# A change to a kernel

A Trainium2 kernel in Tile. Each change is traced through the code before it is run; then its result is given, and at the end why.

## The inputs

From the reference program:

~~~python
kernel_name = 'mk_conv_preact_d2_conv_nhwc192_62bd21'
~~~

The reference program's inputs, by name, type and shape:

~~~text
x: float32 [8, 56, 56, 192]
L0_conv_p_w: float32 [576, 192]
L0_conv_p_b: float32 [576]
L0_conv_q_w: float32 [576, 192]
L0_conv_q_b: float32 [576]
L0_conv_v_w: float32 [576, 192]
L0_conv_v_b: float32 [576]
L0_conv_o_w: float32 [192, 576]
L0_conv_o_b: float32 [192]
L0_conv_slope: float32 [1, 576]
L0_conv_t1_w0: float32 [32, 1]
L0_conv_t1_b0: float32 [32]
L0_conv_t1_ws: float32 [3, 32, 32]
L0_conv_t1_bs: float32 [3, 32]
L0_conv_t1_wo: float32 [576, 32]
L0_conv_t1_bo: float32 [576]
L0_conv_t2_w0: float32 [32, 1]
L0_conv_t2_b0: float32 [32]
L0_conv_t2_ws: float32 [3, 32, 32]
L0_conv_t2_bs: float32 [3, 32]
L0_conv_t2_wo: float32 [576, 32]
L0_conv_t2_bo: float32 [576]
L1_conv_W_in: float32 [768, 192]
L1_conv_conv_w: float32 [384, 1, 3, 3]
L1_conv_conv_b: float32 [384]
L1_conv_x_proj_weight: float32 [8, 44, 384]
L1_conv_dt_projs_weight: float32 [8, 384, 12]
L1_conv_dt_projs_bias: float32 [8, 384]
L1_conv_A_logs: float32 [3072, 16]
L1_conv_Ds: float32 [3072]
L1_conv_ln_w: float32 [384]
L1_conv_ln_b: float32 [384]
L1_conv_W_out: float32 [192, 384]
~~~

## The kernel

This version passes the check below. Parts that the changes do not touch are left out, as marked.

~~~python
from contextlib import ExitStack
import numpy as np
import concourse.bacc as bacc
import concourse.bass as bass
import concourse.tile as tile
from concourse import mybir
from concourse._compat import with_exitstack
from concourse.bass_utils import run_bass_kernel_spmd
from concourse.masks import make_identity
F32 = mybir.dt.float32
AF = mybir.ActivationFunctionType
ALU = mybir.AluOpType
PSUM = bass.MemoryType.PSUM
DRAM = bass.MemoryType.DRAM
IN_TURN = mybir.DependencyInfo(mybir.DependencyClass.Sync, mybir.DependencyReason.DATA)
HW = 56
L = HW * HW
C = 192
CP = 96
NT = 7
T = L // NT
RT = T // HW
D1 = 576
DC = 72
NCH = D1 // DC
LAGS = 2 * HW - 1
RPE = 32
LAMBDA = 0.95
DI = 384
NB = DI // 128
K = 8
N = 16
HN = N // 2
R = 12
XR = 64
W = 127
NG = -(-L // (4 * W))
DIRS = {
# ... lines 39 to 48 left out
def conv_kernel(ctx: ExitStack, tc: tile.TileContext, a: dict, out: bass.AP):
    nc = tc.nc
    B = out.shape[0]
    const = ctx.enter_context(tc.tile_pool(name="const", bufs=1))
    small = ctx.enter_context(tc.tile_pool(name="small", bufs=2))
    dram = ctx.enter_context(tc.tile_pool(name="dram", bufs=1, space=DRAM))
    def load(name, pool=const):
        t = pool.tile(list(a[name].shape), F32, name=name, tag=name)
        nc.sync.dma_start(t, a[name])
        return t
    ident = const.tile([128, 128], F32, name="ident")
    make_identity(nc, ident)
    gmat = load("gmat")
    eps = const.tile([128, 1], F32, name="eps")
    nc.vector.memset(eps, 1e-5)
    gstat = const.tile([CP, B, 2, 2], F32, name="gstat")
    x1d = [dram.tile([CP, 2, L], F32, name=f"x1d{b}") for b in range(B)]
    def group_stats(src, mean, rstd, ps_pool, tag):
        st = small.tile([CP, 2, NT, 6], F32, name="gst")
        mv = small.tile([CP, 2, 2], F32, name="gmv")
# ... lines 69 to 72 left out
        pm = ps_pool.tile([CP, 2], F32, name="pm", tag=tag)
        nc.tensor.matmul(pm, gmat, mv[:, :, 0], start=True, stop=True)
        nc.vector.tensor_copy(mean, pm)
        dv = small.tile([CP, 2], F32, name="gdv")
# ... lines 77 to 79 left out
        pv = ps_pool.tile([CP, 2], F32, name="pv", tag=tag)
        nc.tensor.matmul(pv, gmat, dv, start=True, stop=True)
        sd = small.tile([CP, 2], F32, name="gsd")
        nc.scalar.activation(sd, pv, AF.Sqrt, bias=eps[:CP])
        nc.vector.reciprocal(rstd, sd)
    with ExitStack() as l0:
        w0 = l0.enter_context(tc.tile_pool(name="w0", bufs=1))
        big = l0.enter_context(tc.tile_pool(name="big", bufs=1))
        two = l0.enter_context(tc.tile_pool(name="two", bufs=2))
        ps = l0.enter_context(tc.tile_pool(name="ps", bufs=2, space=PSUM))
        po_pool = l0.enter_context(tc.tile_pool(name="po", bufs=1, space=PSUM))
        wq, wv, wp, wo = (load(n, w0) for n in ("q_wT", "v_wT", "p_wT", "o_wT"))
        qb, vb, pb = (load(n, w0) for n in ("q_b", "v_b", "p_b"))
        ob = load("o_b", w0)
        ad = dram.tile([2, D1, LAGS], F32, name="ad")
        td = dram.tile([2, HW, D1, HW], F32, name="td")
        with tc.tile_pool(name="rpe", bufs=1) as rp:
# ... lines 97 to 100 left out
            zero = rp.tile([DC, HW - 1], F32, name="zero")
            nc.vector.memset(zero, 0.0)
            decay = rp.tile([DC, NCH, LAGS], F32, name="decay")
# ... lines 104 to 114 left out
            for ax, t in enumerate(("t1", "t2")):
                m = {n: load(f"{t}_{n}", rp) for n in ("w0", "b0", "ws", "bs", "wo", "bo")}
                r = rp.tile([RPE, LAGS], F32, name="r0", bufs=2)
                nc.scalar.activation(r, lags, AF.Relu, bias=m["b0"], scale=m["w0"])
                for i in range(3):
                    pr = ps.tile([RPE, LAGS], F32, name="pr", tag="proj")
                    nc.tensor.matmul(pr, m["ws"][:, i, :], r, start=True, stop=True)
                    r = rp.tile([RPE, LAGS], F32, name="r0", bufs=2)
                    nc.scalar.activation(r, pr, AF.Relu, bias=m["bs"][:, i : i + 1])
                am = rp.tile([DC, NCH, LAGS], F32, name="am", bufs=2)
                for ch in range(NCH):
                    pa = ps.tile([DC, LAGS], F32, name="pa", tag="proj")
# ... lines 127 to 136 left out
        lh = [big.tile([120, DC, HW], F32, name=f"lh{i}") for i in range(2)]
        rh = [big.tile([120, DC, HW], F32, name=f"rh{i}") for i in range(2)]
        for t in lh + rh:
            nc.gpsimd.memset(t[32:64], 0.0)
        for b in range(B):
            acc = big.tile([CP, 2, L], F32, name="acc")
            for c in range(2):
                nc.sync.dma_start(acc[:, c, :], a["x"][b, c])
            mean = small.tile([CP, 2], F32, name="mean0")
            rstd = small.tile([CP, 2], F32, name="rstd0")
            group_stats(acc, mean, rstd, ps, "proj")
            xn = big.tile([CP, 2, L], F32, name="xn")
# ... lines 149 to 153 left out
            def project(w, bias, ch, t, name):
                pp = ps.tile([DC, T], F32, name="pp", tag="proj")
# ... lines 156 to 163 left out
                s = two.tile([DC, T], F32, name=name)
                nc.scalar.activation(s, pp, AF.Silu, bias=bias[:, ch : ch + 1])
                return s
            for ch in range(NCH):
# ... lines 168 to 170 left out
                qv = two.tile([DC, L], F32, name="qv")
# ... lines 172 to 175 left out
                for g in range(8):
                    pt = ps.tile([HW, 7, DC], F32, name="pt", tag="turn")
# ... lines 178 to 185 left out
                for g in range(8):
                    pt = ps.tile([HW, 7, DC], F32, name="pt", tag="turn")
# ... lines 188 to 192 left out
                o = big.tile([HW, DC, HW], F32, name="o")
                for g in range(DC // 9):
                    pz = ps.tile([HW, 9, HW], F32, name="pz", tag="toep")
                    for i in range(9):
                        d = g * 9 + i
                        nc.tensor.matmul(pz[:, i, :], lt[:, d, :], rt[:, d, :], start=True, stop=True)
                    if g % 2:
                        nc.vector.tensor_copy(o[:, g * 9 : g * 9 + 9, :], pz)
                    else:
                        nc.scalar.copy(o[:, g * 9 : g * 9 + 9, :], pz)
                for t in range(NT):
                    p = project(wp, pb, ch, t, "p")
                    pt = ps.tile([DC, T], F32, name="pt", tag="turn")
                    for i in range(RT):
                        nc.tensor.transpose(
                            pt[:, i * HW : (i + 1) * HW], o[:, :, t * RT + i], ident[:HW, :HW]
                        )
                    g = two.tile([DC, T], F32, name="g")
                    nc.vector.tensor_mul(g, p, pt)
                    po = po_pool.tile([CP, 2, 512], F32, name="po")
                    for c in range(2):
                        nc.tensor.matmul(
                            po[:, c, :T], wo[:, ch, c * CP : (c + 1) * CP], g, start=True, stop=True
                        )
                    sl_ = slice(t * T, (t + 1) * T)
                    nc.vector.tensor_add(acc[:, :, sl_], acc[:, :, sl_], po[:, :, :T])
            group_stats(acc, gstat[:, b, :, 0], gstat[:, b, :, 1], ps, "proj")
            nc.sync.dma_start(x1d[b], acc)
    w1 = ctx.enter_context(tc.tile_pool(name="w1", bufs=1))
    cw, cb, lnw, lnb, pxb = (load(n, w1) for n in ("conv_w", "conv_b", "ln_w", "ln_b", "px_bias"))
    diag = load("diag", w1)
    an = load("A_logs", w1)
    anf = an.rearrange("p k d n -> p (k d n)")
    nc.scalar.activation(anf, anf, AF.Exp)
    nc.vector.tensor_scalar(anf, anf, -1.0, None, ALU.mult)
    ds = load("Ds", w1)
    dsum = w1.tile([128, NB], F32, name="dsum")
    nc.vector.tensor_reduce(
        dsum, ds.rearrange("p k d -> p d k"), mybir.AxisListType.X, ALU.add
    )
    xod = [[dram.tile([128, NB, L], F32, name=f"xo{b}_{o}") for o in range(3)] for b in range(B)]
    xcd = [dram.tile([128, NB, L], F32, name=f"xc{b}") for b in range(B)]
    ytd = [dram.tile([K, L, DI], F32, name=f"yt{b}") for b in range(B)]
    def halves(t):
        return t.rearrange("p d (h w) -> p d h w", w=HW)
    for b in range(B):
        def normed(pool, t):
            x1 = pool.tile([CP, 2, T], F32, name="x1")
            nc.sync.dma_start(x1, x1d[b][:, :, t * T : (t + 1) * T])
            xn = pool.tile([CP, 2, T], F32, name="x1n")
            for c in range(2):
                nc.vector.tensor_scalar(
                    xn[:, c], x1[:, c], gstat[:, b, c, 0:1], gstat[:, b, c, 1:2], ALU.subtract, ALU.mult
                )
            return x1, xn
        with ExitStack() as st:
            one = st.enter_context(tc.tile_pool(name="prep1", bufs=1))
            pre = st.enter_context(tc.tile_pool(name="prep", bufs=2))
            pm = st.enter_context(tc.tile_pool(name="pp", bufs=4, space=PSUM))
            win = one.tile([CP, 2, 2 * DI], F32, name="win")
            nc.sync.dma_start(win, a["W_inT"])
            xp = [one.tile([128, HW + 2, HW + 2], F32, name=f"xp{d}") for d in range(NB)]
            dg = one.tile([128, NB, 9, 128], F32, name="dg")
            for d in range(NB):
                for edge in (xp[d][:, 0, :], xp[d][:, HW + 1, :], xp[d][:, :, 0], xp[d][:, :, HW + 1]):
                    nc.gpsimd.memset(edge, 0.0)
                for j in range(9):
                    nc.vector.tensor_scalar(
                        dg[:, d, j, :], ident, cw[:, d, j : j + 1], None, ALU.mult
                    )
            for t in range(NT):
                _, xn = normed(pre, t)
                for d in range(NB):
                    pp = pm.tile([128, T], F32, name="pp")
# ... lines 267 to 274 left out
            xc = one.tile([128, NB, L], F32, name="xc")
            xcv = xc.rearrange("p d (h w) -> p d h w", w=HW)
            for t in range(NT):
                for d in range(NB):
                    pc = pm.tile([128, RT, HW], F32, name="pc", tag="pp")
# ... lines 280 to 295 left out
                for o in range(2):
                    xo = pre.tile([128, NB, T], F32, name=f"xo{o}")
                    for par in range(2):
# ... lines 299 to 302 left out
                        if o:
                            nc.gpsimd.tensor_copy(dst, src)
                        else:
                            nc.vector.tensor_copy(dst, src)
                    nc.sync.dma_start(xod[b][o][:, :, t * T : (t + 1) * T], xo)
            xct = xcv.rearrange("p d h w -> p d w h")
            for t in range(NT):
                xo = pre.tile([128, NB, T], F32, name="xo2", tag="xo0")
                for par in range(2):
                    src = xct[:, :, t * RT + par : (t + 1) * RT : 2, :]
                    dst = halves(xo)[:, :, par::2, :]
                    if par:
                        nc.gpsimd.tensor_copy(dst, src[:, :, :, ::-1])
                    else:
                        nc.vector.tensor_copy(dst, src)
                nc.sync.dma_start(xod[b][2][:, :, t * T : (t + 1) * T], xo)
        with ExitStack() as st:
            one = st.enter_context(tc.tile_pool(name="scan1", bufs=1))
            pre = st.enter_context(tc.tile_pool(name="front", bufs=2))
            blk = st.enter_context(tc.tile_pool(name="blk", bufs=5))
            hp = st.enter_context(tc.tile_pool(name="hp", bufs=4))
            cbp = st.enter_context(tc.tile_pool(name="cbp", bufs=3))
            cdp = st.enter_context(tc.tile_pool(name="cdp", bufs=3, space=DRAM))
            pb = st.enter_context(tc.tile_pool(name="pb", bufs=3, space=PSUM))
            pmisc = st.enter_context(tc.tile_pool(name="pmisc", bufs=1, space=PSUM))
            pyp = st.enter_context(tc.tile_pool(name="pyp", bufs=1, space=PSUM))
            das = [one.tile([128, 2, HN, W + 1], F32, name=f"da{i}") for i in range(4)]
            for t in das:
                nc.gpsimd.memset(t[:, :, :, 0], 0.0)
            yps = pyp.tile([W, 2, 2, 128], F32, name="yps")
            st.enter_context(tc.manual_schedule())
            weights = {}
            class Group:
                def __init__(self, k, g):
                    self.k, self.g = k, g
                    self.place, self.o, self.rev = DIRS[k]
                    self.nch = 4 if g < L // (4 * W) else 1
                    self.n = self.nch * W
                    u0 = g * 4 * W
                    self.m = min(self.n, L - u0)
                    self.p0 = L - u0 - self.m if self.rev else u0
                    self.ns = (self.nch + 1) // 2
                    self.ncs = self.nch // self.ns
                    self.w2 = self.ncs * W
                    self.cb, self.dut, self.bd = [], [], []
                    self.tag = "" if self.nch > 1 else "_last"
                def load(self):
                    if self.g == 0:
                        xpw = pre.tile([128, NB, XR], F32, name="xpw")
                        nc.sync.dma_start(xpw, a["x_proj"][:, :, self.k, :])
                        dtw = pre.tile([R + 1, DI], F32, name="dtw")
                        nc.sync.dma_start(dtw, a["dt_w"][:, self.k, :])
                        weights[self.k] = xpw, dtw
                    n, m = self.n, self.m
                    self.xs = pre.tile([128, NB, n], F32, name="xs", tag="xs" + self.tag)
                    lo = n - m if self.rev else 0
                    if m < n:
                        z = slice(0, n - m) if self.rev else slice(m, n)
                        nc.gpsimd.memset(self.xs[:, :, z], 0.0)
                    nc.sync.dma_start(
                        self.xs[:, :, lo : lo + m], xod[b][self.o][:, :, self.p0 : self.p0 + m]
                    )
                def project(self, d):
                    if d == 0:
                        self.px = pmisc.tile([XR, 512], F32, name="px", tag="misc")
                    nc.tensor.matmul(
                        self.px[:, : self.n],
                        weights[self.k][0][:, d],
                        self.xs[:, d],
                        start=(d == 0),
                        stop=(d == NB - 1),
                    )
                def projected(self):
                    self.pxs = pre.tile([XR, self.n], F32, name="pxs", tag="pxs" + self.tag)
                    src = self.px[:, : self.n]
                    if self.rev:
                        src = src[:, ::-1]
                    nc.scalar.activation(self.pxs, src, AF.Identity, bias=pxb)
                def to_dram(self):
                    self.cd = cdp.tile([2, N, 2 * W], F32, name="cd")
                    for s in range(self.ns):
                        nc.sync.dma_start(
                            self.cd[s, :, : self.w2], self.pxs[48 : 48 + N, s * self.w2 : (s + 1) * self.w2]
                        )
                def broadcast(self, s):
                    cbt = cbp.tile([128, N, 2 * W], F32, name="cbt")
                    nc.sync.dma_start(
                        cbt[:, :, : self.w2],
                        self.cd[s : s + 1, :, : self.w2].to_broadcast([128, N, self.w2]),
                    )
                    self.cb.append(cbt)
                def steps(self, d):
                    if d == 0:
                        self.delta = pre.tile([128, NB, self.n], F32, name="delta", tag="delta" + self.tag)
                    self.pd = pmisc.tile([128, 512], F32, name="pd", tag="misc")
                    nc.tensor.matmul(
                        self.pd[:, : self.n],
                        weights[self.k][1][:, d * 128 : (d + 1) * 128],
                        self.pxs[0 : R + 1],
                        start=True,
                        stop=True,
                    )
                def stepped(self, d):
                    nc.scalar.copy(self.delta[:, d], self.pd[:, : self.n])
                def softplus(self):
                    v = self.delta.rearrange("p d l -> p (d l)")
                    nc.scalar.activation(v, v, AF.Softplus)
                def all_steps(self):
                    self.delta = pre.tile([128, NB, self.n], F32, name="delta", tag="delta" + self.tag)
                    self.pd = pmisc.tile([128, 512], F32, name="pd", tag="misc")
                    for d in range(NB):
                        nc.tensor.matmul(
                            self.pd[:, d * self.n : (d + 1) * self.n],
                            weights[self.k][1][:, d * 128 : (d + 1) * 128],
                            self.pxs[0 : R + 1],
                            start=True,
                            stop=True,
                        )
                def all_stepped(self):
                    nc.scalar.activation(
                        self.delta.rearrange("p d l -> p (d l)"), self.pd[:, : NB * self.n], AF.Softplus
                    )
                def product(self, c):
                    part = slice(c * W, (c + 1) * W)
                    xs = self.xs[:, :, ::-1] if self.rev else self.xs
                    self.du = pre.tile([128, NB, W], F32, name="du")
                    nc.gpsimd.tensor_mul(self.du, self.delta[:, :, part], xs[:, :, part])
                def turn(self, c):
                    self.pt = pmisc.tile([W, 512], F32, name="pt", tag="misc")
                    for d in range(NB):
                        nc.tensor.transpose(self.pt[:, d * 128 : (d + 1) * 128], self.du[:, d], ident)
                    nc.tensor.transpose(
                        self.pt[:, DI : DI + XR], self.pxs[:, c * W : (c + 1) * W], ident[:XR, :XR]
                    )
                def turned(self, c):
                    dut = blk.tile([W, DI], F32, name="dut")
                    nc.scalar.copy(dut, self.pt[:, :DI])
                    self.dut.append(dut)
                def diagonal(self, c):
                    bd = blk.tile([W, N, 64], F32, name="bd")
                    nc.vector.tensor_tensor(
                        bd,
                        diag[:W].rearrange("p (o j) -> p o j", o=1).to_broadcast([W, N, 64]),
                        self.pt[:, DI + 32 : DI + 32 + N]
                        .rearrange("p (n o) -> p n o", o=1)
                        .to_broadcast([W, N, 64]),
                        ALU.mult,
                    )
                    self.bd.append(bd)
                def plan(self, at):
                    f = self.first
                    if self.nch == 1:
                        for d in range(NB):
                            at("PE", f - 23, self.project, d)
                        at("ACT", f - 22, self.projected)
                        at("SP", f - 22, self.to_dram)
                        at("PE", f - 21, self.all_steps)
                        at("ACT", f - 20, self.all_stepped)
                        start = f - 19
                    else:
                        for d in range(NB):
                            at("PE", f - 22 + d, self.project, d)
                            at("PE", f - 18 + 2 * d, self.steps, d)
                            at("ACT", f - 17 + 2 * d, self.stepped, d)
                        at("ACT", f - 19, self.projected)
                        at("SP", f - 19, self.to_dram)
                        at("ACT", f - 12, self.softplus)
                        start = f - 10
                    for c in range(self.nch):
                        at("POOL", start + 2 * c - 1, self.product, c)
                        at("PE", start + 2 * c, self.turn, c)
                        at("ACT", start + 2 * c + 1, self.turned, c)
                        at("DVE", start + 2 * c + 2, self.diagonal, c)
            def states(half):
                return slice(half * HN, half * HN + HN)
            class Pair:
                def __init__(self, G, s, d, i):
                    self.G, self.s, self.d, self.i = G, s, d, i
                    self.ended = [None, None]
                def exps(self, half):
                    G = self.G
                    da = das[2 * (self.i % 2) + half]
                    src = G.delta[:, self.d, self.s * 2 * W : self.s * 2 * W + G.w2]
                    for n in range(HN):
                        col = half * HN + n
                        yield nc.scalar.activation(
                            da[:, : G.ncs, n, 1:],
                            src.rearrange("p (c t) -> p c t", t=W),
                            AF.Exp,
                            scale=an[:, G.k, self.d, col : col + 1],
                        )
                def summed(self):
                    G = self.G
                    if self.d == 0:
                        G.yt = pre.tile([W, 2, DI], F32, name="yt")
                    nc.scalar.copy(
                        G.yt[:, : G.ncs, self.d * 128 : (self.d + 1) * 128], yps[:, self.i % 2, : G.ncs]
                    )
                def store(self):
                    G = self.G
                    for c in range(G.ncs):
                        u = (self.s * 2 + c) * W
                        r = min(W, G.m - u)
                        first = G.g * 4 * W + u
                        nc.sync.dma_start(ytd[b][G.place, first : first + r, :], G.yt[:r, c])
            class Unit:
                def __init__(self, P, c, half):
                    self.P, self.c, self.half = P, c, half
                def products(self, r):
                    P = self.P
                    dut, bd = P.G.dut[2 * P.s + self.c], P.G.bd[2 * P.s + self.c]
                    nr = min(64, W - 64 * r)
                    for q in range(2):
                        n0 = self.half * HN + 4 * q
                        part = slice(64 * r, 64 * r + nr)
                        mm = nc.tensor.matmul(
                            self.bx[:, 4 * q : 4 * q + 4, 1 + 64 * r : 1 + 64 * r + nr],
                            dut[part, P.d * 128 : (P.d + 1) * 128],
                            bd[part, n0 : n0 + 4, :nr],
                            start=True,
                            stop=True,
                        )
                        if r:
                            tc.add_manual_dep(mm.ins, self.slot, IN_TURN, reason="bank")
                        else:
                            self.last = mm.ins.name
                def low(self):
                    self.bx = pb.tile([128, HN, W + 1], F32, name="bx")
                    self.products(0)
                def before(self):
                    P = self.P
                    if self.c:
                        prev = P.ended[self.half][:, :, W]
                    else:
                        prev = P.carry[:, P.d, states(self.half)]
                    slot = nc.scalar.copy(self.bx[:, :, 0], prev)
                    tc.add_manual_dep(slot.ins, self.last, IN_TURN, reason="bank")
                    self.slot = slot.ins.name
                def high(self):
                    self.products(1)
                def scan(self):
                    P = self.P
                    self.h = hp.tile([128, HN, W + 1], F32, name="h")
                    nc.vector.tensor_tensor_scan(
                        self.h.rearrange("p n t -> p (n t)"),
                        das[2 * (P.i % 2) + self.half][:, self.c].rearrange("p n t -> p (n t)"),
                        self.bx.rearrange("p n t -> p (n t)"),
                        0.0,
                        ALU.mult,
                        ALU.add,
                    )
                    P.ended[self.half] = self.h
                def keep(self):
                    P = self.P
                    nc.scalar.copy(P.carry[:, P.d, states(self.half)], self.h[:, :, W])
                def times_c(self):
                    P, G = self.P, self.P.G
                    self.hc = hp.tile([128, HN, W], F32, name="hc")
                    nc.gpsimd.tensor_tensor(
                        self.hc,
                        self.h[:, :, 1:],
                        G.cb[P.s][:, states(self.half), self.c * W : (self.c + 1) * W],
                        ALU.mult,
                    )
                def sums(self):
                    for n in range(HN):
                        nc.tensor.matmul(
                            yps[:, self.P.i % 2, self.c],
                            lhsT=self.hc[:, n],
                            rhs=ident,
                            start=(self.half == 0 and self.c == 0 and n == 0),
                            stop=(self.half == 1 and n == HN - 1),
                            is_transpose=True,
                            skip_group_check=True,
                        )
            groups = [Group(k, g) for k in DIRS for g in range(NG)]
            pairs, units, cb_uses = [], [], []
            for G in groups:
                G.first = len(units)
                for s in range(G.ns):
                    for d in range(NB):
                        P = Pair(G, s, d, len(pairs))
                        P.first = len(units)
                        pairs.append(P)
                        units += [Unit(P, c, half) for c in range(G.ncs) for half in range(2)]
                    cb_uses.append((G, s, len(units)))
            plan = {}
            def at(engine, step, call, *args):
                plan.setdefault((engine, step), []).append((call, args))
            def do(engine, step):
                calls = plan.pop((engine, step), [])
                for call, args in calls:
                    call(*args)
                return len(calls)
            for i, G in enumerate(groups):
                G.plan(at)
                at("SP", max(G.first - 34, -25), G.load)
            for i, (G, s, _) in enumerate(cb_uses):
                free = cb_uses[i - 3][2] + 2 if i >= 3 else -99
                at("SP", max(G.first + 12 * s - 15, free), G.broadcast, s)
            for step in range(-25, -2):
                for engine in ("DVE", "PE", "ACT", "SP", "POOL"):
                    do(engine, step)
            exps = [(P, half, e) for P in pairs for half in range(2) for e in [P.exps(half)]]
            left = HN
            credit = 0.0
            def may_exp(t):
                if not exps:
                    return False
                P, half, _ = exps[0]
                if P.i >= 2:
                    Q = pairs[P.i - 2]
                    if t <= Q.first + 2 * Q.G.ncs - 2 + half:
                        return False
                return True
            def must_exp(t):
                if not exps:
                    return False
                P, half, _ = exps[0]
                return t >= P.first + half - 1
            def one_exp():
                nonlocal left
                next(exps[0][2])
                left -= 1
                if left == 0:
                    exps.pop(0)
                    left = HN
            def unit(t):
                return units[t] if 0 <= t < len(units) else None
            carry = None
            store = None
            for t in range(-2, len(units) + 6):
                credit = min(credit, 0.0) + 2.4
                if (U := unit(t + 1)) is not None:
                    if U.P.G.g == 0 and t + 1 == U.P.G.first:
                        carry = one.tile([128, NB, N], F32, name="carry", bufs=2)
                        nc.gpsimd.memset(carry, 0.0)
                    U.P.carry = carry
                if (U := unit(t + 2)) is not None:
                    U.low()
                if (U := unit(t + 1)) is not None:
                    U.before()
                    U.high()
                    credit -= 0.1
                if (U := unit(t - 1)) is not None and U.c == U.P.G.ncs - 1 and U.P.G.g < NG - 1:
                    U.keep()
                    credit -= 0.1
                if store is not None:
                    store.store()
                    store = None
                if (U := unit(t - 4)) is not None and U.half and U.c == U.P.G.ncs - 1:
                    U.P.summed()
                    credit -= 0.35
                    if U.P.d == NB - 1:
                        store = U.P
                if (U := unit(t - 3)) is not None:
                    U.sums()
                n = do("ACT", t)
                credit -= 0.5 * n
                while must_exp(t):
                    one_exp()
                    credit -= 0.4
                do("DVE", t)
                if (U := unit(t)) is not None:
                    U.scan()
                do("PE", t)
                if (U := unit(t - 1)) is not None:
                    U.times_c()
                do("POOL", t)
                do("SP", t)
                while credit > 0.2 and may_exp(t):
                    one_exp()
                    credit -= 0.4
            assert not (plan or exps or store)
        with ExitStack() as st:
            one = st.enter_context(tc.tile_pool(name="ln1", bufs=1))
            wk = st.enter_context(tc.tile_pool(name="ln", bufs=2))
            pm = st.enter_context(tc.tile_pool(name="lnp", bufs=2, space=PSUM))
            py = st.enter_context(tc.tile_pool(name="lny", bufs=2, space=PSUM))
            win = one.tile([CP, 2, 2 * DI], F32, name="win")
            nc.sync.dma_start(win, a["W_inT"])
            wout = one.tile([128, NB, C], F32, name="wout")
            nc.sync.dma_start(wout, a["W_outT"])
            ones = one.tile([128, 128], F32, name="ones")
            nc.vector.memset(ones, 1.0 / DI)
            for t in range(NT):
                pos = slice(t * T, (t + 1) * T)
                x1, xn = normed(wk, t)
                xc = wk.tile([128, NB, T], F32, name="xc")
                nc.sync.dma_start(xc, xcd[b][:, :, pos])
                ysum = py.tile([128, NB, 512], F32, name="ysum", tag="py")
                yv = ysum[:, :, :T].rearrange("p d (h w) -> p d h w", w=HW)
                for h0 in (0, 1, 4, 5):
                    yk = wk.tile([2 * HW, K, DI], F32, name="yk", bufs=3)
                    h = t * RT + h0
                    for place, o, rev in DIRS.values():
                        if o == 2:
                            continue
                        eng = nc.scalar if rev else nc.sync
                        for i in range(2):
                            at = (HW - 3 - h if rev else h) + 2 * i
                            eng.dma_start(
                                yk[i * HW : (i + 1) * HW, place], ytd[b][place, at * HW : (at + 1) * HW]
                            )
                    for rev in range(2):
# ... lines 708 to 738 left out
                y = wk.tile([128, NB, T], F32, name="y")
# ... lines 740 to 743 left out
                p1 = pm.tile([128, T], F32, name="p1", tag="pm")
                for d in range(NB):
                    nc.tensor.matmul(p1, ones, y[:, d], start=(d == 0), stop=(d == NB - 1))
                yc = wk.tile([128, NB, T], F32, name="yc")
                for d in range(NB):
                    nc.vector.tensor_sub(yc[:, d], y[:, d], p1)
                sq = wk.tile([128, NB, T], F32, name="sq")
                nc.scalar.activation(sq, yc, AF.Square)
                p2 = pm.tile([128, T], F32, name="p2", tag="pm")
                for d in range(NB):
                    nc.tensor.matmul(p2, ones, sq[:, d], start=(d == 0), stop=(d == NB - 1))
                rs = wk.tile([128, T], F32, name="rs")
                nc.scalar.activation(rs, p2, AF.Sqrt, bias=eps)
                nc.vector.reciprocal(rs, rs)
                pz = py.tile([128, NB, 512], F32, name="pz", tag="py")
# ... lines 759 to 767 left out
                sz = wk.tile([128, NB, T], F32, name="sz", tag="sq")
# ... lines 769 to 775 left out
                po = py.tile([128, NB, 512], F32, name="po", tag="py")
# ... lines 777 to 787 left out
def _laid_out(i):
    def t(v):
        return np.ascontiguousarray(np.asarray(v, np.float32))
    def split(v, p):
        v = np.asarray(v, np.float32)
        return t(np.swapaxes(v.reshape(-1, p, *v.shape[1:]), 0, 1))
    a = {}
    x = np.asarray(i["x"], np.float32)
    a["x"] = t(x.reshape(x.shape[0], L, 2, CP).transpose(0, 2, 3, 1))
    for n in "qvp":
        a[f"{n}_wT"] = split(np.asarray(i[f"L0_conv_{n}_w"]).T, CP)
        a[f"{n}_b"] = split(i[f"L0_conv_{n}_b"], DC)
    a["o_wT"] = split(np.asarray(i["L0_conv_o_w"]).T, DC)
    a["o_b"] = split(i["L0_conv_o_b"], CP)
    a["slope"] = split(np.asarray(i["L0_conv_slope"])[0], DC)
    for n in ("t1", "t2"):
        p = f"L0_conv_{n}_"
        a[f"{n}_w0"] = t(i[p + "w0"])
        a[f"{n}_b0"] = t(np.asarray(i[p + "b0"])[:, None])
        a[f"{n}_ws"] = t(np.asarray(i[p + "ws"]).transpose(2, 0, 1))
        a[f"{n}_bs"] = t(np.asarray(i[p + "bs"]).T)
        a[f"{n}_wo"] = t(np.asarray(i[p + "wo"]).T)
        a[f"{n}_bo"] = split(i[p + "bo"], DC)
    p = "L1_conv_"
    a["W_inT"] = split(np.asarray(i[p + "W_in"]).T, CP)
    a["conv_w"] = split(np.asarray(i[p + "conv_w"]).reshape(DI, 9), 128)
    for n in ("conv_b", "ln_w", "ln_b"):
        a[n] = split(i[p + n], 128)
    xw = np.asarray(i[p + "x_proj_weight"], np.float32)
    padded = np.zeros((K, XR, DI), np.float32)
    padded[:, :R] = xw[:, :R]
    padded[:, 32 : 32 + N] = xw[:, R : R + N]
    padded[:, 48 : 48 + N] = xw[:, R + N :]
    a["x_proj"] = t(padded.reshape(K, XR, NB, 128).transpose(3, 2, 0, 1))
    a["px_bias"] = t((np.arange(XR) == R)[:, None])
    a["diag"] = t(np.arange(128)[:, None] % 64 == np.arange(64))
    dw = np.asarray(i[p + "dt_projs_weight"], np.float32).transpose(2, 0, 1)
    a["dt_w"] = t(np.concatenate([dw, np.asarray(i[p + "dt_projs_bias"], np.float32)[None]], 0))
    a["A_logs"] = t(np.asarray(i[p + "A_logs"]).reshape(K, NB, 128, N).transpose(2, 0, 1, 3))
    a["Ds"] = t(np.asarray(i[p + "Ds"]).reshape(K, NB, 128).transpose(2, 0, 1))
    a["W_outT"] = split(np.asarray(i[p + "W_out"]).T, 128)
    a["gmat"] = np.kron(np.eye(CP // 6), np.full((6, 6), 1 / 6)).astype(np.float32)
    lag = np.arange(1 - HW, HW, dtype=np.float32)
    a["lags"] = t(np.broadcast_to(np.where(lag < 0, -HW - lag, lag), (RPE, LAGS)))
    return a
def kernel(**inputs):
    arrays = _laid_out(inputs)
    nc = bacc.Bacc("TRN2", target_bir_lowering=False, num_devices=1)
    aps = {
        n: nc.dram_tensor(f"in_{n}", v.shape, F32, kind="ExternalInput").ap() for n, v in arrays.items()
    }
    B = arrays["x"].shape[0]
    out = nc.dram_tensor("out_y", (B, 2, CP, L), F32, kind="ExternalOutput").ap()
    with tile.TileContext(nc) as tc:
        conv_kernel(tc, aps, out)
    r = run_bass_kernel_spmd(nc, [{f"in_{n}": v for n, v in arrays.items()}], core_ids=[0])
    y = np.asarray(r.results[0]["out_y"])
    return np.ascontiguousarray(y.transpose(0, 3, 1, 2)).reshape(B, HW, HW, C)
~~~

## The check

Each version is built for the chip and then run in the instruction-level simulator with its race detector on. The run must end, and the outputs must be finite and agree with the reference within bounds. A version can fail by a data race, a semaphore race, a deadlock, NaN or inf, wrong values, a read of memory that it has not written, or a refusal by the build. The simulator fills memory that was never written with NaN and refuses most reads of bytes that still belong to an earlier tile. Tile gives a tile its slot at its first write; tiles of one tag take their slots in the order in which the code first writes them, while other ready work may be reordered; a deadlock over slots is found when the kernel is built. The race detector takes semaphore waits and drains, with what follows from them, as order. Queue order serves between TensorE's matmuls and transposes, except in the row-tile case below; on another engine it does not order a compute instruction's write after an earlier compute instruction's read, whatever the distance. It also counts as data races, when nothing orders them, two engines on one PSUM bank and 32-partition quadrant, reads included; two matmuls from different row tiles of one tiling mode into one bank and quadrant; and two Pool instructions in which different Q7 cores both read or both write the same 16 partitions, the cores being counted from each operand's start partition. A wait on an engine's compute instruction covers its earlier compute instructions. Most reads of SBUF or PSUM bytes last written under another tensor's name are refused, padding included.

## Change 1, to the kernel above

~~~diff
--- before.py
+++ after.py
@@ -12,7 +12,6 @@
 ALU = mybir.AluOpType
 PSUM = bass.MemoryType.PSUM
 DRAM = bass.MemoryType.DRAM
-IN_TURN = mybir.DependencyInfo(mybir.DependencyClass.Sync, mybir.DependencyReason.DATA)
 HW = 56
 L = HW * HW
 C = 192
@@ -508,38 +507,30 @@
             class Unit:
                 def __init__(self, P, c, half):
                     self.P, self.c, self.half = P, c, half
-                def products(self, r):
+                def products(self, turn):
                     P = self.P
                     dut, bd = P.G.dut[2 * P.s + self.c], P.G.bd[2 * P.s + self.c]
-                    nr = min(64, W - 64 * r)
-                    for q in range(2):
+                    if turn == 0:
+                        self.bx = pb.tile([128, HN, W + 1], F32, name="bx")
+                    for r in range(2):
+                        q = (r + turn) % 2
                         n0 = self.half * HN + 4 * q
-                        part = slice(64 * r, 64 * r + nr)
-                        mm = nc.tensor.matmul(
+                        nr = min(64, W - 64 * r)
+                        rows = slice(64 * r, 64 * r + nr)
+                        nc.tensor.matmul(
                             self.bx[:, 4 * q : 4 * q + 4, 1 + 64 * r : 1 + 64 * r + nr],
-                            dut[part, P.d * 128 : (P.d + 1) * 128],
-                            bd[part, n0 : n0 + 4, :nr],
+                            dut[rows, P.d * 128 : (P.d + 1) * 128],
+                            bd[rows, n0 : n0 + 4, :nr],
                             start=True,
                             stop=True,
                         )
-                        if r:
-                            tc.add_manual_dep(mm.ins, self.slot, IN_TURN, reason="bank")
-                        else:
-                            self.last = mm.ins.name
-                def low(self):
-                    self.bx = pb.tile([128, HN, W + 1], F32, name="bx")
-                    self.products(0)
                 def before(self):
                     P = self.P
                     if self.c:
                         prev = P.ended[self.half][:, :, W]
                     else:
                         prev = P.carry[:, P.d, states(self.half)]
-                    slot = nc.scalar.copy(self.bx[:, :, 0], prev)
-                    tc.add_manual_dep(slot.ins, self.last, IN_TURN, reason="bank")
-                    self.slot = slot.ins.name
-                def high(self):
-                    self.products(1)
+                    nc.scalar.copy(self.bx[:, :, 0], prev)
                 def scan(self):
                     P = self.P
                     self.h = hp.tile([128, HN, W + 1], F32, name="h")
@@ -590,10 +581,11 @@
             def at(engine, step, call, *args):
                 plan.setdefault((engine, step), []).append((call, args))
             def do(engine, step):
-                calls = plan.pop((engine, step), [])
-                for call, args in calls:
+                cost = 0.0
+                for call, args in plan.pop((engine, step), []):
                     call(*args)
-                return len(calls)
+                    cost += 3.5 if call.__name__ in ("softplus", "all_stepped") else 0.5
+                return cost
             for i, G in enumerate(groups):
                 G.plan(at)
                 at("SP", max(G.first - 34, -25), G.load)
@@ -638,11 +630,15 @@
                         carry = one.tile([128, NB, N], F32, name="carry", bufs=2)
                         nc.gpsimd.memset(carry, 0.0)
                     U.P.carry = carry
+                if (U := unit(t + 1)) is not None:
+                    U.products(1)
                 if (U := unit(t + 2)) is not None:
-                    U.low()
+                    U.products(0)
+                    if t < 3:
+                        drain = pmisc.tile([128, 128], F32, name="drain", tag="misc")
+                        nc.tensor.transpose(drain, ident, ident)
                 if (U := unit(t + 1)) is not None:
                     U.before()
-                    U.high()
                     credit -= 0.1
                 if (U := unit(t - 1)) is not None and U.c == U.P.G.ncs - 1 and U.P.G.g < NG - 1:
                     U.keep()
@@ -657,8 +653,7 @@
                         store = U.P
                 if (U := unit(t - 3)) is not None:
                     U.sums()
-                n = do("ACT", t)
-                credit -= 0.5 * n
+                credit -= do("ACT", t)
                 while must_exp(t):
                     one_exp()
                     credit -= 0.4
~~~

### Trace

1. The diff, hunk by hunk.
 - `IN_TURN` is deleted.
 - `low`/`high` give way to `products(turn)`, which writes bx (pool pb, PSUM). q now alternates against r, and both manual dependencies around the slot copy go.
 - `do` returns a cost, 3.5 for `softplus`/`all_stepped` and 0.5 otherwise.
 - The main loop issues `products(1)` for unit t+1, then `products(0)` for t+2. For t<3 a transpose follows into a new `drain` tile, tag misc. `before` follows that.
 - `credit` subtracts that cost.

2. `IN_TURN`: the printed uses are the two removed `add_manual_dep` calls. No other printed line names it.

3. Coverage of bx. It is [128, 8, 128] F32, 4096 bytes, so q=0 is its first bank and q=1 its second. Turn 0 gives (r0,q0) and (r1,q1); turn 1 gives (r0,q1) and (r1,q0). r=0 writes columns 1..64, and r=1 (nr=63) writes 65..127. `before` writes column 0 of all eight rows. All 128 columns are written before the scan reads them. The second `start=True` in a bank clears bits, not data, and nothing accumulates, so the first block stays intact.

4. Do two row tiles meet in one bank? r=0 contracts partitions 0..63 and r=1 contracts 64..126, which are row tiles 0 and 64 of one mode. Inside one call they hit different banks. `products(1)` of t+1 and `products(0)` of t+2 use different slots of the three. The remaining pair is turn 0 against turn 1 of one unit: bank 0 takes row tile 0 and then row tile 64, bank 1 the reverse. The old ACT copy that stood between them is gone, so what stands there now has to be found.

5. TensorE order by hand.
 - t=-2: products(0) of U0, drain.
 - t=-1: products(1) of U0, products(0) of U1, drain.
 - t=0, 1, 2: the same pattern, each ending in a drain.
 - t=3: products(1) of U4, products(0) of U5, then `sums` of U0, since unit(t-3) exists from here.
 - Middle, t=50: products(1) of U51, products(0) of U52, sums of U47; at t=51, products(1) of U52.
 - Last: products(0) of unit len-1 at t=len-2, sums of unit len-5, then products(1) at t=len-1.

 Every unit has one instruction over all 128 rows between its turns: the drain transposes ident (128 partitions), and `sums` takes `hc[:, n]` (128 partitions). Such an instruction is not of the 64-row mode. The check excludes queue order only across row tiles, and counts a pair only within one tiling mode. Row tile 0, then the full array, then row tile 64 is a chain of queue-ordered steps. The Trainium skill's tensor page also states that matmuls start and end in program order. `manual_schedule` fixes the issue order in which this chain stands. It closes, resting on the full-array step.

6. Does `before` collide with TensorE? It is traced after both turns of its unit, and its access touches both banks. Bank tracking within a tensor serialises two engines on one bank. yps shows this at work without manual edges: `summed` reads one half of the bank while `sums` writes the other half. ACT thus waits for the last matmul of turn 1, which covers the earlier ones. No later matmul enters that bx until its slot is freed. The scan reads the whole tile after the copy. Closed.

7. Slot reuse of bx: at step t, `products(0)` of U(t+2) takes the slot of U(t-1), whose scan was traced at step t-1. That scan needs only work traced before it, such as `before(U(t-1))`, the exps of its half and earlier matmuls, so there is no cycle. PSUM banks: 3×2 for pb, 1 misc, 1 yps (2×2×128×4 = 2048 bytes), eight in all. The drain tile of 512 bytes fits misc.

8. Can the drain deadlock over misc, which has one slot? G0 has first=0 and start=-10, so `turn(3)` is at -4, `turned(3)` at -3 and `diagonal(3)` on DVE at -10+6+2 = -2. The preliminary loop ends at -3, so that diagonal is traced in the main loop at t=-2, after the drain. The drain therefore waits for a reader of pt traced later. Is there a cycle? The diagonal needs pt (transposes earlier on TensorE), diag and a bd slot, the fourth use of five. Nothing ahead of it on DVE needs the drain, and nothing it needs is behind the drain on TensorE. TensorE waits for DVE and DVE proceeds. This is a delay, provided the scheduler orders per engine and lets other ready work go first.

9. The later drains: at t=-1..2 the previous misc tile is a drain with no reader. G1 has first=24, and `project(0)` falls at step 2, in `do("PE", 2)`, after the drain of t=2. `project(1)` is at 3, when no drain is issued. px is therefore never interrupted. The drain's output is fp32 in PSUM and its operands are SBUF ident, written long before. No one reads the drain, and px, pd and pt are each read only where they were written.

10. Do early products read missing operands? `products(0)` now also reads rows 64..126 of dut and bd at t+2. Those tiles are written whole: U0 needs bd[0], diagonal at -8; U12 needs bd[2], at -4; U24 needs G1's bd[0], at 16, against use at t=22. The last use of a bd stays turn 1 at t+1, as `high` was. With five slots, G1's c3 at step 22 replaces G0's c2, last used at t=20 for U21. Fine.

11. Credit: the heavier charge can only postpone optional exps. `must_exp` still forces them at P.first+half-1, before the scan of that half, so the final assert holds. Delta reuse: G+2 writes at G.first+30 and G's last exps are forced by G.first+20. `call.__name__` exists on bound methods, and all planned calls are such.

12. Values: `before` still copies `ended` of the unit two earlier or the carry. `keep` and its position are untouched.

13. Weighing: no certain fault was met. The riskiest new access is turn 1 into a bank holding the other row tile's block, closed by the full-array `sums` or `nc.tensor.transpose(drain, ident, ident)` between turns. The second risk is the drain at t=-2 waiting on `diagonal(3)`, which is acyclic by step 8. The forecast is a pass, with the remainder on a race report or a slot deadlock.

Verdict before the run: it passes the check (chance of passing: 80 in 100).

### Result

The version failed with a data race.

~~~text
PsumBankConflict: PSUM bank conflict (core 0): PE WRITE(bx_30606) and the earlier PE WRITE(bx_30606) both use PSUM bank 1, partitions 0-31, and nothing orders them: the earlier instruction is PE instruction #19253 and engine PE is only synchronized with PE instructions through #19251. PSUM collision: two Tensor Engine matmuls from different row tiles (stationary operands at SBUF partitions 64 and 0, tiling mode 64x128) write the same PSUM bank quadrant (partitions 0-127 and 0-127) without ordering. The PE array runs different row tiles of one tiling mode concurrently; on trn2 this is NRT error 1004 (PSUM_COLLISION) at 4 or more fp32 columns per matmul and silently wrong sums at 1-2 columns.
Prior Instruction I-30608 :  PE Matmult out=[dt.float32@bx_30606_set+577:[[1024, 128], [128, 4], [1, 63]]] in=[dt.float32@bd_30573_set+65792:[[1024, 63], [64, 4], [1, 63]], dt.float32@dut_30569_set+24576:[[384, 63], [1, 128]]] start_tensor_calc=True stop_tensor_calc=True tile_size=(64, 128) tile_position=(64, 0)  update:S[PE_49]+=2
Current Instruction I-30621 :  PE Matmult out=[dt.float32@bx_30606_set+513:[[1024, 128], [128, 4], [1, 64]]] in=[dt.float32@bd_30573_set+256:[[1024, 64], [1, 256]], dt.float32@dut_30569_set:[[384, 64], [1, 128]]] start_tensor_calc=True stop_tensor_calc=True tile_size=(64, 128) tile_position=(0, 0) 
~~~

## Trying a fix

The prior write, I-30608 at offset 577, is (r1, q1) of turn 0; I-30621 at 513 is (r0, q1) of turn 1. Counting names from `bx_30606` gives unit 0: drain 30609-30610, diagonal 30611-30612, six exps, carry 30619-30620, then 30621. Row tiles 64 and 0 write bank 1, and PE order reaches only #19251, before turn 0. The split into `products(0)` and `products(1)` without `IN_TURN` edges left no semaphore between them. The drain, which `manual_schedule` keeps between the two turns, fails to order them. A repair that keeps the two row tiles of one tiling mode in one bank and quadrant needs, for every unit, an explicit drain or a semaphore path from turn 0 to turn 1, here one through another engine. The previous unit's slot copy already stands there; unit 0 has none and needs one.

~~~diff
--- before.py
+++ after.py
@@ -13,4 +13,5 @@
 PSUM = bass.MemoryType.PSUM
 DRAM = bass.MemoryType.DRAM
+IN_TURN = mybir.DependencyInfo(mybir.DependencyClass.Sync, mybir.DependencyReason.DATA)
 HW = 56
 L = HW * HW
@@ -518,5 +519,5 @@
                         nr = min(64, W - 64 * r)
                         rows = slice(64 * r, 64 * r + nr)
-                        nc.tensor.matmul(
+                        mm = nc.tensor.matmul(
                             self.bx[:, 4 * q : 4 * q + 4, 1 + 64 * r : 1 + 64 * r + nr],
                             dut[rows, P.d * 128 : (P.d + 1) * 128],
@@ -525,4 +526,8 @@
                             stop=True,
                         )
+                        if turn:
+                            tc.add_manual_dep(mm.ins, self.between, IN_TURN, reason="bank")
+                        else:
+                            self.last = mm.ins.name
                 def before(self):
                     P = self.P
@@ -531,5 +536,5 @@
                     else:
                         prev = P.carry[:, P.d, states(self.half)]
-                    nc.scalar.copy(self.bx[:, :, 0], prev)
+                    return nc.scalar.copy(self.bx[:, :, 0], prev)
                 def scan(self):
                     P = self.P
@@ -635,10 +640,13 @@
                 if (U := unit(t + 2)) is not None:
                     U.products(0)
-                    if t < 3:
-                        drain = pmisc.tile([128, 128], F32, name="drain", tag="misc")
-                        nc.tensor.transpose(drain, ident, ident)
                 if (U := unit(t + 1)) is not None:
-                    U.before()
+                    slot = U.before()
                     credit -= 0.1
+                else:
+                    mark = small.tile([CP, 2], F32, name="mark", tag="gsd")
+                    slot = nc.scalar.copy(mark[:, 0:1], eps[:CP])
+                if (U := unit(t + 2)) is not None:
+                    tc.add_manual_dep(slot.ins, U.last, IN_TURN, reason="bank")
+                    U.between = slot.ins.name
                 if (U := unit(t - 1)) is not None and U.c == U.P.G.ncs - 1 and U.P.G.g < NG - 1:
                     U.keep()
~~~

Each ACT copy waits for the next unit's turn 0, and both turn 1 matmuls wait for that copy, so row tiles 64 and 0 are ordered by semaphores. No cycle shows: the copy needs scan t-1 and matmuls already issued, none needing that copy. `mark` shares the slots of `gsd`, so it adds no space. Removing the drain frees misc of its wait. The remaining risk is a bank conflict between slot copies and matmuls, or a stricter scheduler. Chance of passing: 80 in 100.

The patched version passed the check.

The pass confirms the semaphore path from turn 0 through an ACT copy to turn 1; the patched version was not run on a chip. It cures the fault and keeps the alternating banks. Turn 1 now waits for the previous unit's slot copy, or in unit 0 for the first `mark` copy, and the drain is gone. "Each ACT copy waits" is too wide: the last unit's copy has no next unit, and seven trailing `mark` copies serve nothing. The drain stood between the turns, since `manual_schedule` fixes the issue order, and did not order them.

## Why change 1 failed

The rule that decides comes from the check: TensorE queue order does not serve between matmuls from different row tiles of one tiling mode into one bank and quadrant, so a semaphore wait or a drain is needed. The transpose named `drain` is only a matmul, and any wait it carries is for its own slot in `pmisc`. Before the change, the slot copy waited for `self.last` and the high matmuls waited for `self.slot`.

Chip harm is unclear. The Trainium skill's PSUM page says row tiles colliding on one bank and quadrant raise error 1004; whether a full-array matmul between them separates them was not tested.

The trace in hindsight. Step 5 went wrong. It examined the pair that step 4 had named, then closed it with "Row tile 0, then the full array, then row tile 64 is a chain of queue-ordered steps." That assumed queue order composes through a full-array instruction. The check says queue order serves "except in the row-tile case below" and that waits and drains count. `nc.tensor.transpose(drain, ident, ident)` and `sums` make turn 1 wait for nothing that itself waited for turn 0. The step was right that the drain is issued between the turns, since `manual_schedule` fixes the issue order. Its last bullet is one step late: `products(0)` of unit len-1 comes at t=len-3, with `sums` of unit len-6, and its `products(1)` at t=len-2. Step 11 has a like slip: the first write of the reused `delta` is `stepped(0)` at G.first+31, and +30 is only its tile() call. Neither slip touches the verdict.

The cited start and end order of matmuls does not settle it: the same tensor page shows row tiles overlapping, starting about 4 ns apart.

The removed lines `tc.add_manual_dep(mm.ins, self.slot, IN_TURN, reason="bank")` and `tc.add_manual_dep(slot.ins, self.last, IN_TURN, reason="bank")` showed before the run that the kernel carried this order through ACT. Step 2 checked them only as uses of a deleted name. Step 13 ranked the right access as riskiest but repeated the closure. The slot deadlock weighed in step 8 did not occur, since the build gave a program.

To carry over. When a change removes a dependency between matmuls of different row tiles in one PSUM bank and quadrant, look for a semaphore wait or a drain that still orders the second matmul after the first. An intervening full-array matmul is neither.
